# A change to a kernel

A Trainium2 kernel in raw Bass for eight cores. Each change is traced through the code before it is run; then its result is given, and at the end why.

## The inputs

From the reference program:

~~~python
kernel_name = 'mk_vit_tower_d1_tok_img2048_r4_9c4b92'
~~~

The reference program's inputs, by name, type and shape, before any split over the cores:

~~~text
x: float32 [16, 192, 64, 2]
L0_tok_log_dt: float32 [192]
L0_tok_B_ri: float32 [192, 64, 2]
L0_tok_inv_A_real: float32 [192, 64]
L0_tok_A_imag: float32 [192, 64]
L0_attn_qk_w: float32 [512, 512]
L0_attn_vg_w: float32 [1024, 512]
L0_attn_o_w: float32 [512, 512]
L0_attn_a_w: float32 [16, 512]
L0_attn_b_w: float32 [16, 512]
L0_attn_b_bias: float32 [16]
L0_attn_beta_bias: float32 [16]
L0_attn_A_log: float32 [16]
L0_attn_dt_bias: float32 [16]
L0_attn_q_conv_w: float32 [256, 1, 4]
L0_attn_k_conv_w: float32 [256, 1, 4]
L0_attn_v_conv_w: float32 [512, 1, 4]
L0_ffn_gate_up_packed: int32 [2816, 64]
L0_ffn_gate_up_scales: float16 [4, 2816]
L0_ffn_down_packed: int32 [512, 176]
L0_ffn_down_scales: float16 [11, 512]
~~~

## The kernel

This version passes the check below. Parts that the changes do not touch are left out, as marked.

~~~python
import math
from contextlib import ExitStack
import concourse.bass as bass
from concourse import mybir
F32 = mybir.dt.float32
F16 = mybir.dt.float16
F8 = mybir.dt.float8e4
I32 = mybir.dt.int32
ALU = mybir.AluOpType
ACT = mybir.ActivationFunctionType
X = mybir.AxisListType.X
CORES = 8
P = 128
B = 2
T = 192
C = 512
N = 64
H, DK, DV = 16, 16, 32
TC = P // B
NCH = T // TC
SUB = 16
NS = TC // SUB
HH, H8 = 2, 8
U = B * HH
KC = C // P
TAPS = 4
HIST = TAPS - 1
NM = 8
FF = 1408
KF = FF // P
DOWN_FIRST = 6
FG = 2 * FF
NA, NB = 16, 32
HT = T // 2
TP = 16
PC = TC // (2 * TP)
R_POWERS = ((1, 2), (2, 4), (3, 8), (4, 16))
L_POWERS = ((5, 1), (6, 2), (7, 4), (8, 8))
DVE_LEFTS = (1,)
SAMPLES = U * NS
PAIR, COLS = 2 * SUB, 3 * 2 * SUB
# ... lines 42 to 54 left out
UP_PIECES = 4
# ... lines 56 to 65 left out
CODE_LOADS = [10] * UP_PIECES + [9] + [2] * (KF - DOWN_TILES)
# ... lines 67 to 75 left out
def program(nc, ins, out):
    ctx = ExitStack()
    def sb(name, shape, dt=F32):
        return ctx.enter_context(nc.sbuf_tensor(name, shape, dt))
    def sem(name):
        return ctx.enter_context(nc.semaphore(name))
    def dram(name, shape):
        return nc.dram_tensor(name, shape, F32, kind="Internal").ap()
    with ctx:
        names = {"ident": P, "pairs": 2, "by_head": SPAN, "by_row": 4 * SPAN, "lower": 2 * SUB * SUB, "taps": NM * TAPS, "pair_bias": 3}
        consts = sb("consts", [P, sum(names.values())])
        ident, pairs, by_head, by_row, lower, taps, pair_bias = (
            consts[:, a - w:a] for a, w in ((sum(list(names.values())[:n + 1]), w) for n, w in enumerate(names.values())))
# ... lines 89 to 91 left out
        shift = sb("shift", [P, 2], I32)
        decay_rate = sb("decay_rate", [P, 1])
        wqkv, wg, wo = sb("wqkv", [P, KC, 2 * C]), sb("wg", [P, KC, C]), sb("wo", [P, KC, C])
        wab = sb("wab", [P, KC, 2 * H])
        wgu, wdn = sb("wgu", [P, KC, FG]), sb("wdn", [P, KF, C])
        work = sb("work", [P, KF * P + 4 * P + KC * P])
        hid = work[:, 0:KF * P].rearrange("p (m r) -> p m r", r=P)
        sg = work[:, KF * P:(KF + 4) * P].rearrange("p (k n) -> p k n", k=2)
# ... lines 100 to 107 stand in the diff
        stat = sb("stat", [P, NCH, 2, 16])
        cb, cv = sb("cb", [P, NM, B, HIST + TC]), sb("cv", [P, NM, P])
        ee, yy = sb("ee", [P, C]), sb("yy", [P, C])
        gate = sb("gate", [P, KC, P])
        arena = sb("arena", [P, SAMPLES * COLS + SAMPLES * 2 * PAIR])
        tpk = arena[:, 0:SAMPLES * COLS].rearrange("p (n x) -> p n x", x=COLS)
        kksb = arena[:, SAMPLES * COLS:].rearrange("p (n x) -> p n x", x=2 * PAIR)
        kq = sb("kq", [P, 2, SAMPLES, 2, PAIR])
        kt = sb("kt", [P, SAMPLES, PAIR])
        vt, vsb = sb("vt", [P, SAMPLES, DV]), sb("vsb", [P, 2, SAMPLES, DV])
        zz = sb("zz", [P, 2, SAMPLES, 2 * PAIR])
        kkp, zp = sb("kkp", [P, SUB, PAIR]), sb("zp", [P, 4, SUB])
        inv, inv_t = sb("inv", [P, 2, SUB]), sb("inv_t", [P, 2, SUB])
        mask_q = sb("mask_q", [P, SUB, SUB])
        gw = sb("gw", [P, 12, SUB])
        gp = sb("gp", [P, 2, 2 * SUB])
        dec = sb("dec", [P, SUB, SUB])
        am, tm = sb("am", [P, 17 * SUB]), sb("tm", [P, 17 * SUB])
        xm, prod = sb("xm", [P, 64]), ee
        zsb = am[0:2 * H, 0:P]
        pz = sb("pz", [P, SUB, PZ])
        pzh = sb("pzh", [P, 2, SAMPLES, PZ])
        state, carry, rr = sb("state", [P, U, DV]), sb("carry", [P, 3, U, DV]), sb("rr", [P, U, DV])
        osb, norms = sb("osb", [P, SAMPLES, DV]), sb("norms", [P, 3, SAMPLES])
# ... lines 132 to 135 left out
        xri = arena[:, 2120:2120 + 4 * HT].rearrange("p (r t b) -> p r t b", r=2, b=B)
        flat = wdn[:].rearrange("p k n -> p (k n)")
        def cut(q):
            k = q % 2
            if q < UP_PIECES:
                width, nib = UPW, flat[:, 3 * UPW + k * UPW:3 * UPW + (k + 1) * UPW]
# ... lines 142 to 148 stand in the diff
        ps = ctx.enter_context(nc.psum_tensor("ps", [P, 8, 512], F32))
        hd = dram("h_scratch", (NCH, TC, NA, B, NB))
        kkd = dram("kk_scratch", (NCH, SAMPLES, H8 // 2, SUB, 2, PAIR))
        pzd = dram("pz_scratch", (NCH, P, SUB, PZ))
        block = ctx.enter_context(nc.Block())
        def sems(prefix, names):
            return [sem(prefix + n) for n in names.split()]
# ... lines 156 to 162 stand in the diff
        l_sq, l_sum, l_in = sems("l_", "sq sum in")
        k_bd, k_gram, k_sb, k_out, k_in, k_t = sems("k_", "bd gram sb out in t")
        v_sb = sem("v_sb")
        p_z, p_e, p_one, p_ln, p_dif, p_dec, p_mask, p_pz, p_out, p_in = sems("p_", "z e one ln dif dec mask pz out in")
        r_sol, r_key, r_z, r_zp, r_ks, r_r, r_zk, r_s, r_o = sems("r_", "sol key z zp ks r zk s o")
        o_sq, o_on, o_g, o_att, o_res = sems("o_", "sq on g att res")
        f_xn, f_xTp, f_xT, f_gu, f_sg, f_hid, f_y, f_sy, f_res, f_out = sems("f_", "xn xTp xT gu sg hid y sy res out")
        dve_done, pool_done = sem("dve_done"), sem("pool_done")
        N_CONST = 2
        def sp_order(made, fetch, load, evacuate, pairwise, invert, samplewise, down):
# ... lines 173 to 176 left out
            made(0)
            fetch(0)
            evacuate(0)
# ... lines 180 to 183 left out
            made(1)
            invert(0)
            samplewise(0)
            fetch(1)
            load(4)
            evacuate(1)
            pairwise(1)
            made(2)
            fetch(2)
            invert(1)
            samplewise(1)
            evacuate(2)
# ... lines 196 to 198 left out
            down(0)
            down(1)
            down(2)
        def dve_order(rights, lefts, codes, normalise, take, decays, growth, spans, masks, flip, invert, start, resid, renew, output, gated, attend, hidden, down):
# ... lines 203 to 207 left out
            normalise(0)
            codes(1)
            rights(2)
            take(0, 0)
            decays(0)
            rights(3)
            growth(0)
            flip(0)
            spans(0)
            masks(0)
            take(0, 1)
            rights(4)
# ... lines 220 to 229 stand in the diff
            resid(0, 2)
            renew(0, 2)
            resid(0, 3)
            renew(0, 3)
            codes(7)
            output(0)
            gated(0)
            decays(1)
            take(1, 0)
            growth(1)
            attend(0)
            codes(3)
            spans(1)
# ... lines 243 to 249 left out
            take(1, 1)
            hidden(0, 4)
            start(1)
            normalise(2)
            resid(1, 0)
# ... lines 255 to 257 left out
            resid(1, 1)
            take(2, 0)
            renew(1, 1)
            resid(1, 2)
            renew(1, 2)
            resid(1, 3)
# ... lines 264 to 281 left out
            resid(2, 1)
            renew(2, 1)
            hidden(1, 3)
            resid(2, 2)
            renew(2, 2)
            resid(2, 3)
            renew(2, 3)
            output(2)
# ... lines 290 to 292 left out
            attend(2)
            hidden(2, 0)
            hidden(2, 1)
            down(1)
# ... lines 297 to 300 left out
            down(2)
        def pool_order(lefts, codes):
# ... lines 303 to 307 left out
            lefts(3)
            codes(6)
            lefts(4)
            lefts(5)
            codes(2)
# ... lines 313 to 321 stand in the diff
            fetch(0)
            normalise(0)
# ... lines 324 to 330 stand in the diff
            take(0, 1)
            decays(0)
            growth(0)
            half(2)
            sums(0)
# ... lines 336 to 345 stand in the diff
            start(0, 0)
            start(0, 1)
            half(4)
# ... lines 349 to 355 stand in the diff
            take(1, 1)
            act_qk(1)
            growth(1)
            expand(1)
            opened(1)
            attend(0)
            evacuate(1, 0)
            half(5)
            rotate(0)
            evacuate(1, 1)
            sums(1)
            spans(1)
# ... lines 368 to 372 left out
            act_v(1)
            solve(1)
            hidden(0, 5)
            start(1, 0)
            normalise(2)
            start(1, 1)
            turn(2)
            gates(2)
            take(2, 0)
            spread(2)
            act_qk(2)
            take(2, 1)
            expand(2)
            sums(2)
            decays(2)
            growth(2)
            output(1)
            evacuate(2, 0)
            spans(2)
            evacuate(2, 1)
            down(0)
            attend(1)
            rotate(1)
            hidden(1, 0)
            opened(2)
            hidden(1, 1)
            act_v(2)
            solve(2)
# ... lines 401 to 404 left out
            output(2)
            hidden(1, 4)
            hidden(1, 5)
            attend(2)
            rotate(2)
            down(1)
# ... lines 411 to 416 left out
            down(2)
        def pe_order(tok, normalise, project, ab, spread, opened, sums, gram, start, keys, parts, attend, rotate, hidden, down_first, down, warm):
            tok(0)
            tok(1)
            normalise(0)
            project(0, 0)
            ab(0)
# ... lines 424 to 430 stand in the diff
            tok(3)
            start(0, 0)
# ... lines 433 to 438 stand in the diff
            ab(1)
            keys(0, 2)
            parts(0, 2)
            keys(0, 3)
            parts(0, 3)
            project(1, 0)
            spread(1)
            project(1, 1)
            tok(5)
            attend(0)
            sums(1)
            opened(1)
            gram(1)
            rotate(0)
            hidden(0, 0)
            hidden(0, 1)
            keys(1, 0)
# ... lines 456 to 461 left out
            normalise(2)
# ... lines 463 to 465 left out
            keys(1, 1)
            spread(2)
            project(2, 1)
            parts(1, 1)
            sums(2)
            keys(1, 2)
# ... lines 472 to 488 left out
            keys(2, 1)
            parts(2, 1)
            keys(2, 2)
            parts(2, 2)
            hidden(1, 4)
            keys(2, 3)
# ... lines 495 to 497 left out
            attend(2)
            down(1)
            rotate(2)
# ... lines 501 to 507 left out
            down(2)
        def counted(order, names):
            before, passed = {}, dict.fromkeys(names, 0)
            def noting(name):
                def piece(*at_):
                    before[(name, *at_)] = dict(passed)
                    passed[name] += 1
                return piece
# ... lines 516 to 522 stand in the diff
            scale = cut(q)[1]
            if q < UP_PIECES:
                sides = lambda a: a.rearrange("p (a n) -> p a n", a=2)
                return [(sides(wgu[:, k, :])[:, :, q * UP_HALF:(q + 1) * UP_HALF], sides(value[:, k:4 * UPW:4]), sides(scale)) for k in range(KC)]
            if q == UP_PIECES:
                odd = cut(q)[0].bitcast(F8)
                return [(wdn[:, k, :], (odd if k % 2 else value)[:, k // 2:4 * C:4], scale) for k in range(DOWN_TILES)]
            return [(wdn[:, DOWN_TILES + q - UP_PIECES - 1, :], value[:, 3:4 * C:4], scale)]
        def decoded_before(engine, q):
            passed = DECODE[:DECODE.index(q) + 1]
            engine.wait_ge(dve_decoded, sum(DVE_TILES[p] for p in passed))
            engine.wait_ge(pool_decoded, sum(POOL_TILES[p] for p in passed))
        def sample(g, b, s):
            return (g * B + b) * NS + s
        def by_sample(a):
            return a.rearrange("p (g n h i) -> p g h n i", g=HH, h=2, i=SUB)
        def token_rows(g):
            return hsb[32 * g:32 * g + NA * B, :].rearrange("p (q l) -> p q l", l=NB)
        def token_major(c, b):
            return htok[b * TC:(b + 1) * TC, c, :].rearrange("t (a l) -> t a l", l=NB)
        units = [(g, b) for g in range(HH) for b in range(B)]
        quads = [slice(PAIR * k, PAIR * (k + 1)) for k in range(P // PAIR)]
        def conv_rows(m):
            if m < 4:
                return cv[:, m, :].rearrange("p (b t) -> p b t", b=B), lambda a: a
            there = by_sample(cv[:, 4:8, :].rearrange("p m r -> p (m r)"))[:, (m - 4) // 2, (m - 4) % 2]
            return there.rearrange("p (b s) i -> p b s i", b=B), lambda a: a.rearrange("p b (s i) -> p b s i", i=SUB)
# ... lines 550 to 554 left out
        def _(sp):
# ... lines 556 to 559 left out
            for dst, name in ((wqkv, "wqkv"), (wg, "wg"), (wo, "wo")):
                sp.dma_start(dst[:], ins[name].rearrange("(k p) n -> p k n", p=P)).then_inc(weights_in, 16)
            sp.dma_start(wab[:], ins["wab"].rearrange("(k p) n -> p k n", p=P)).then_inc(weights_in, 16)
            def load_codes(q):
# ... lines 564 to 567 left out
                if q < UP_PIECES:
                    cols = slice(q * UPW, (q + 1) * UPW)
                    for half in range(2):
                        sp.dma_start(words_[half * N:(half + 1) * N], ins["gup"][:, cols]).then_inc(code_in[q], 16)
# ... lines 572 to 574 left out
                elif q == UP_PIECES:
                    sp.wait_ge(a_h, NCH * PC)
                    sp.dma_start(words_[:, 0:C], ins["dnp"][0:P, :]).then_inc(code_in[q], 16)
                    for g in range(8):
                        sp.dma_start(scale[g * 16:g * 16 + 16, 0:C], ins["dns"][g:g + 1, :].to_broadcast([16, C])).then_inc(code_in[q], 16)
                else:
                    y = q - UP_PIECES - 1
                    rest = ins["dnp"][P + 16 * y:P + 16 * y + 16, :]
                    sp.dma_start(words_[:, 0:C], rest.unsqueeze(1).to_broadcast([16, 8, C])).then_inc(code_in[q], 16)
                    sp.dma_start(scale[:, 0:C], ins["dns"][8 + y:9 + y, :].to_broadcast([P, C])).then_inc(code_in[q], 16)
            def made(c):
                sp.wait_ge(a_hsb, 2 * c + 2)
                for g in range(4 if c else 2):
                    sp.dma_start(hd[c, g::4].rearrange("q a b l -> (a b) q l"), token_rows(g)).then_inc(a_hout, 16)
            def fetch(c):
                sp.wait_ge(a_hout, 16 * 4 * (c + 1))
                for b in range(B if c else 1):
                    sp.dma_start(token_major(c, b), hd[c, :, :, b, :]).then_inc(a_hin, 16)
            def evacuate(c):
                sp.wait_ge(k_sb, HH * (c + 1))
                for k, rows_ in enumerate(quads):
                    dst = kkd[c, :, k].rearrange("n j h x -> j n (h x)")
                    sp.dma_start(dst, kksb[rows_.start:rows_.start + SUB]).then_inc(k_out, 16)
# ... lines 598 to 605 left out
            def samplewise(c):
# ... lines 607 to 609 left out
                src = pzd[c].rearrange("(n h) i x -> (h i) n x", h=H8)
                sp.dma_start(pzh[:, c % 2], src).then_inc(p_in, 16)
            def down(c):
                sp.wait_ge(f_res, c + 1)
                for b in range(B):
                    sp.dma_start(out[b, c * TC:(c + 1) * TC, :], htok[b * TC:(b + 1) * TC, c, :]).then_inc(f_out, 16)
            sp_order(made, fetch, load_codes, evacuate, pairwise, invert, samplewise, down)
            sp.wait_ge(a_hout, 16 * 4 * NCH)
# ... lines 618 to 621 left out
        def _(dve):
            count = [0]
            def go(i):
                count[0] += 1
                i.then_inc(dve_done, 1)
            def settle():
                dve.wait_ge(dve_done, count[0])
# ... lines 629 to 638 stand in the diff
            k, r, bits = expw[0], expw[1], expw[2].bitcast(I32)
            def behind(n):
                dve.wait_ge(dve_done, count[0] - n)
                return dve
            halves_ = slice(0, HT), slice(HT, 2 * HT + 1)
# ... lines 644 to 711 left out
            def squares(k):
                lo, im = power_at(k), imaginary_at(k)
                both = powers[:, lo:im + 1:im - lo, :]
                dve.wait_ge(a_pow, k) if k else None
                go(behind(1).tensor_tensor(sq2, both, both, ALU.mult))
                dve.scalar_tensor_tensor(powers[:, imaginary_at(k + 1), :], powers[:, lo, :], 2.0, powers[:, im, :], ALU.mult, ALU.mult).then_inc(a_pow, 1)
# ... lines 718 to 748 left out
            fr4, fi4 = (a.unsqueeze(1).unsqueeze(3).to_broadcast([P, 2, HT, B]) for a in (fr, fi))
            x1, x2 = (arena[:, k * 4 * HT:(k + 1) * 4 * HT].rearrange("p (r t b) -> p r t b", r=2, b=B) for k in (0, 2))
# ... lines 751 to 755 left out
            dve.wait_ge(a_pow, 8)
            settle()
            dve.tensor_tensor(first[:, 0], x1[:, 0], x2[:, 0], ALU.subtract).then_inc(a_first, 1)
            dve.scalar_tensor_tensor(first[:, 1], x1[:, 1], -1.0, x2[:, 1], ALU.mult, ALU.subtract).then_inc(a_first, 1)
            dve.wait_ge(const_in, 16 * N_CONST)
            settle()
            dve.wait_ge(a_first, 2)
            dve.tensor_tensor(pair_bias[:, 1:2], pair_bias[:, 1:2], pair_bias[:, 2:3], ALU.add).then_inc(dve_set, 1)
# ... lines 764 to 770 stand in the diff
                    at_ = power_at(k)
                    full = [P, 2, TP, m]
                    old, new = right[:, :, :, 0:m], right[:, :, :, m:2 * m]
                    cross = ee[:, 0:2 * TP * m].rearrange("p (r t j) -> p r t j", r=2, j=m)
                    go(dve.tensor_tensor(new, old, powers[:, at_, cols].unsqueeze(1).unsqueeze(3).to_broadcast(full), ALU.mult))
                    step(dve.tensor_tensor(cross, right[:, ::-1, :, 0:m], powers[:, at_ + 1:at_ + 3, cols].unsqueeze(3).to_broadcast(full), ALU.mult))
                    last = dve.tensor_tensor(new, new, cross, ALU.add)
# ... lines 778 to 785 stand in the diff
                    full = [P, 2, TP, w]
                    old, new = left[:, :, :, 0:w], left[:, :, :, w:2 * w]
                    cross = ee[:, 0:2 * TP * w].rearrange("p (r t j) -> p r t j", r=2, j=w)
# ... lines 789 to 795 stand in the diff
                if q in UNPACK_AFTER:
                    decoded_before(dve, UNPACK_AFTER[q])
                def unpacking(part, spare):
# ... lines 799 to 805 stand in the diff
                    unpacking(src, spare).then_inc(unpacked, 1)
                else:
                    by = shift[:, 0:1] if q < UP_PIECES else shift[:, 1:2]
                    step(dve.tensor_scalar(nib, src, by, HIGH_NIBBLES, ALU.logical_shift_left, ALU.bitwise_and))
                    unpacking(nib, src).then_inc(unpacked, 1)
                dve.wait_ge(unpacked, DECODE.index(q) + 1)
                for tile, value, scale in coded(q)[POOL_TILES[q]:]:
                    dve.tensor_tensor(tile, value, scale, ALU.mult).then_inc(dve_decoded, 1)
            def rsqrt(y, v, t, by_row=False):
                step(dve.tensor_scalar(y.bitcast(I32), v.bitcast(I32), -0.5, RSQRT_BITS, ALU.mult, ALU.add))
# ... lines 816 to 824 left out
            def norm(c, w, src):
                st = stat[:, c, w]
                step(dve.bn_stats(st[:, 0:6], src))
# ... lines 828 to 835 left out
            def normalise(c):
                dve.wait_ge(a_hin, 16 * B * (c + 1))
                norm(c, 0, htok[:, c, :])
            def take(c, half):
                dve.wait_ge(b_tap, NM * c + 4 * half + 4)
                ms = range(4 * half, 4 * half + 4)
                for q in range(1, TAPS):
                    for m in ms:
                        there, like = conv_rows(m)
                        i = dve.scalar_tensor_tensor(there, like(cb[:, m, :, q:q + TC]), taps[:, m, q:q + 1], there, ALU.mult, ALU.add)
                        i.then_inc(b_conv, 1) if half == 0 and (q, m) == (TAPS - 1, ms[-1]) else go(i)
# ... lines 847 to 850 left out
                dve.wait_ge(b_vadd if half else b_conv, c + 1)
                dve.tensor_copy(cb[:, ms[0]:ms[-1] + 1, :, 0:HIST], cb[:, ms[0]:ms[-1] + 1, :, TC:TC + HIST]).then_inc(b_vhist if half else b_hist, 1)
            full = [P, SUB, SUB]
            def decays(c):
# ... lines 855 to 859 left out
            def growth(c):
# ... lines 861 to 866 left out
            def spans(c):
# ... lines 868 to 895 left out
            def invert(c):
# ... lines 897 to 903 left out
                turn = xm[:, 0:8].rearrange("p (g i) -> p g i", i=2)
# ... lines 905 to 933 left out
            def resid(c, s):
                n = NS * c + s
                here, by_unit, grown_k, _, decay = unit_parts(c, s)
                dve.wait_ge(p_in, 16 * (c + 1))
                dve.wait_ge(r_ks, n + 1)
                step(dve.tensor_tensor(carry[:, 0], by_unit(ps[:, 7, 0:P]), grown_k, ALU.mult))
                dve.wait_ge(v_sb, c + 1)
                dve.tensor_tensor(rr[:], carry[:, 0], vsb[:, c % 2, here, :], ALU.subtract).then_inc(r_r, 1)
                dve.wait_ge(r_s, n)
                step(dve.tensor_tensor(carry[:, 1], state[:], decay, ALU.mult))
            def renew(c, s):
# ... lines 945 to 947 left out
                dve.tensor_tensor(state[:], carry[:, 1], by_unit(ps[:, 3, 0:P]), ALU.subtract).then_inc(r_s, 1)
                step(dve.tensor_tensor(carry[:, 2], by_unit(ps[:, 3, P:2 * P]), grown_q, ALU.mult))
                dve.wait_ge(o_on, c)
                dve.tensor_tensor(osb[:, here, :], carry[:, 2], by_unit(ps[:, 3, 2 * P:3 * P]), ALU.subtract).then_inc(r_o, 1)
            def output(c):
                total, root, spare = norms[:, 0], norms[:, 1], norms[:, 2]
# ... lines 954 to 956 left out
                rsqrt(root, total, spare)
                step(dve.tensor_tensor(osb[:], osb[:], root.unsqueeze(2).to_broadcast([P, SAMPLES, DV]), ALU.mult))
                dve.transpose(yy[:], osb[:].rearrange("p n v -> p (n v)")).then_inc(o_on, 1)
            def gated(c):
# ... lines 961 to 965 left out
                for g in range(HH):
                    there, opened = (a[:, 2 * g:2 * g + 2, :].rearrange("p h (n i) -> p h n i", i=SUB) for a in (of, gate))
                    i = dve.tensor_tensor(there, by_sample(yy[:])[:, g], opened, ALU.mult)
                i.then_inc(o_g, 1)
            def attend(c):
                dve.wait_ge(o_att, c + 1)
                dve.tensor_tensor(htok[:, c, :], htok[:, c, :], ps[:, OUT_BANK[c], :], ALU.add).then_inc(o_res, 1)
                dve.wait_ge(o_res, c + 1)
                norm(c, 1, htok[:, c, :])
            def hidden(c, j):
# ... lines 976 to 979 left out
                dve.tensor_tensor(hid[:, m:m + w, :].rearrange("p m r -> p (m r)"), sg[:, n % 2, 0:w * P], ps[:, 4 + n % 2, 2 * P:(2 + w) * P], ALU.mult).then_inc(f_hid, 1)
            def down(c):
                st = stat[:, c, 1]
                dve.wait_ge(f_sy, c + 1)
                step(dve.tensor_scalar(st[:, 12:13], st[:, 12:13], 1.0 / C, EPS_Y / FP8_SCALE ** 4, ALU.mult, ALU.add))
                rsqrt(st[:, 13:14], st[:, 12:13], st[:, 14:15], True)
                dve.scalar_tensor_tensor(htok[:, c, :], ps[:, 6, :], st[:, 13:14], htok[:, c, :], ALU.mult, ALU.add).then_inc(f_res, 1)
# ... lines 987 to 993 stand in the diff
                i.then_inc(pool_done, 1)
            def settle():
                pool.wait_ge(pool_done, count[0])
            def step(i):
                go(i)
                settle()
            def lefts(i):
                cols = slice(i * TP, (i + 1) * TP)
# ... lines 1002 to 1008 stand in the diff
                    full = [P, 2, TP, w]
                    old, new = left[:, :, :, 0:w], left[:, :, :, w:2 * w]
                    real = powers[:, at_, cols].unsqueeze(1).unsqueeze(3).to_broadcast(full)
                    sides = powers[:, at_ + 1:at_ + 3, cols].unsqueeze(3).to_broadcast(full)
                    go(pool.tensor_tensor(new, old, real, ALU.mult))
                    if m < NA // 2:
                        cross = left_t[:].rearrange("p t a -> p (t a)")[:, 0:2 * TP * w].rearrange("p (r t j) -> p r t j", r=2, j=w)
                        step(pool.tensor_tensor(cross, left[:, ::-1, :, 0:w], sides, ALU.mult))
# ... lines 1017 to 1021 left out
                    pool.tensor_tensor(new[:, 1], new[:, 1], left_t[:], ALU.add).then_inc(a_left, 1)
            def codes(q):
                pool.wait_ge(unpacked, DECODE.index(q) + 1)
                if q == UP_PIECES:
# ... lines 1026 to 1030 left out
        def _(act):
            act.dma_start(cc[:, 0:3, :], ins["coef"]).then_inc(set_in, 16)
            act.wait_ge(sin_in, 1)
            act.activation(cc[:, 6:8, :], cc[:, 6:8, :], ACT.Sin).then_inc(sin_out, 1)
            act.wait_ge(a_pow, 4)
            act.activation(powers[:, 3:13:3, :], powers[:, 4:14:3, :], ACT.Copy, scale=-1.0).then_inc(a_neg, 1)
# ... lines 1037 to 1055 stand in the diff
                    act.dma_start(hd[c, g::4].rearrange("q a b l -> (a b) q l"), token_rows(g)).then_inc(a_hout, 16)
            def fetch(c):
                act.wait_ge(a_hout, 16 * 4 * (c + 1))
                act.dma_start(token_major(c, 1), hd[c, :, :, 1, :]).then_inc(a_hin, 16)
            def rows_used(*piece):
                n = before_act[piece]
                act.wait_ge(b_xTp, n["normalise"])
                act.wait_ge(l_sum, n["act_qk"])
                act.wait_ge(f_xTp, n["attend"])
                act.wait_ge(f_sy, n["down"])
            def normalise(c):
                st = stat[:, c, 0]
                act.wait_ge(n_scale, before_dve["normalise", c]["normalise"] + before_dve["normalise", c]["attend"] + 1)
                rows_used("normalise", c)
                act.activation(xn[:], htok[:, c, :], ACT.Identity, scale=st[:, 9:10], bias=st[:, 11:12]).then_inc(b_xn, 1)
            def turn(c):
# ... lines 1072 to 1075 left out
                act.activation(xT[:].rearrange("p k r -> p (k r)"), ps[:, 4, :], ACT.Copy).then_inc(b_xT, 1)
            def taken(c, half):
                ms = slice(4 * half, 4 * half + 4)
                act.wait_ge(b_qkv, 2 * c + half + 1)
                act.activation(cb[:, ms, :, HIST:], ps[:, 5 - half, :].rearrange("p (m b t) -> p m b t", m=4, b=B), ACT.Copy).then_inc(b_cb, 1)
                act.wait_ge(b_cb, 2 * c + half + 1)
                for m in range(4 * half, 4 * half + 4):
                    there, like = conv_rows(m)
                    act.activation(there, like(cb[:, m, :, 0:TC]), ACT.Copy, scale=taps[:, m, 0:1]).then_inc(b_tap, 1)
            def take(c, half):
                if half == 0:
# ... lines 1087 to 1094 left out
            def act_qk(c):
# ... lines 1096 to 1100 left out
            def expand(c):
# ... lines 1102 to 1104 left out
                for which in (1, 0):
                    src = cv[:, 2 * which:2 * which + 2, :].rearrange("p g (n i) -> p g n i", i=SUB)
                    for h in range(2):
                        dst = kq[:, c % 2, :, which, h * SUB:(h + 1) * SUB].rearrange("p (g n) i -> p g n i", g=HH)
                        act.activation(dst, src, ACT.Copy, scale=pairs[:, h:h + 1]).then_inc(k_bd, 1)
            def solve(c):
                act.wait_ge(p_in, 16 * (c + 1))
                act.wait_ge(r_z, HH * c)
                for h in range(2):
                    dst = tpk[:, :, 0:2 * PAIR].rearrange("p n (z x) -> p n z x", z=2)[:, :, :, h * SUB:(h + 1) * SUB]
                    src = pzh[:, c % 2, :, 0:2 * SUB].rearrange("p n (z x) -> p n z x", z=2)
                    act.activation(dst, src, ACT.Copy, scale=pairs[:, h:h + 1]).then_inc(r_sol, 1)
            def sums(c):
                act.wait_ge(l_sum, c + 1)
                act.wait_ge(p_mask, c)
                act.activation(zp[:, 2:4, :], ps[:, 5, 0:2 * SUB].rearrange("p (z i) -> p z i", z=2)[:, ::-1], ACT.Copy).then_inc(l_in, 1)
            def gates(c):
                act.wait_ge(b_ab, c + 1)
                act.wait_ge(p_pz, c)
                act.activation(zsb, ps[0:2 * H, 6, 0:P], ACT.Copy).then_inc(b_zsb, 1)
            def spread(c):
                act.wait_ge(b_zp, c + 1)
                act.wait_ge(p_z, c)
                act.activation(zp[:, 0:2, :], ps[:, 6, P:P + 2 * SUB].rearrange("p (z i) -> p z i", z=2), ACT.Copy).then_inc(b_zin, 1)
            def act_v(c):
                act.wait_ge(b_vadd, c + 1)
                if c >= 2:
                    act.wait_ge(r_r, NS * (c - 1))
                act.activation(vsb[:, c % 2], vt[:], ACT.Silu).then_inc(v_sb, 1)
            def opened(c):
                act.wait_ge(b_gp, c + 1)
                act.wait_ge(o_g, c)
                act.activation(gate[:].rearrange("p m r -> p (m r)"), ps[:, 6, :], ACT.Silu).then_inc(b_gate, 1)
            def decays(c):
                act.wait_ge(p_z, c + 1)
                act.activation(gw[:, 4:6, :], gw[:, 2:4, :], ACT.Exp).then_inc(p_e, 1)
            def growth(c):
                act.wait_ge(p_one, c + 1)
                act.activation(gw[:, 7, :], gw[:, 4, :], ACT.Ln).then_inc(p_ln, 1)
            def spans(c):
# ... lines 1145 to 1147 left out
                act.activation(gw[:, 9, :], gp[:, 0, SUB:], ACT.Exp).then_inc(p_dec, 1)
            def evacuate(c, g):
                act.wait_ge(k_out, 64 * c)
                act.wait_ge(k_gram, HH * c + g + 1)
                dst = kksb[:, g * B * NS:(g + 1) * B * NS, :].rearrange("p n (h q i) -> p n q h i", h=2, q=2)
                src = ps[:, 1 + g, :].rearrange("p (n q h i) -> p n q h i", q=2, h=2, i=SUB)
                for q in range(2):
                    i = act.activation(dst[:, :, q], src[:, :, q], ACT.Copy)
                i.then_inc(k_sb, 1)
            def start(c, g):
# ... lines 1158 to 1160 left out
                act.activation(zz[:, c % 2, g * B * NS:(g + 1) * B * NS, :].rearrange("p n x -> p (n x)"), ps[:, 1 + g, :], ACT.Copy).then_inc(r_zp, 1)
            def output(c):
# ... lines 1163 to 1165 left out
            def attend(c):
                st = stat[:, c, 1]
                act.wait_ge(n_scale, before_dve["attend", c]["normalise"] + before_dve["attend", c]["attend"] + 1)
                rows_used("attend", c)
                src = htok[:, c, :].rearrange("p (w k s) -> p k s w", k=KC, s=2)
                act.activation(xn[:].rearrange("p (k s w) -> p k s w", k=KC, s=2), src, ACT.Identity, scale=st[:, 9:10], bias=st[:, 11:12]).then_inc(f_xn, 1)
            def rotate(c):
                act.wait_ge(f_xTp, c + 1)
                act.wait_ge(f_gu, len(PAIRS) * c)
                act.activation(x2T[:].rearrange("p k r -> p (k r)"), ps[:, OUT_BANK[c], :], ACT.Copy).then_inc(f_xT, 1)
            def hidden(c, j):
# ... lines 1177 to 1179 left out
                if n >= 2:
                    act.wait_ge(f_hid, n - 1)
                act.activation(sg[:, n % 2, 0:w * P], ps[:, 4 + n % 2, 0:w * P], ACT.Silu, scale=FP8_SCALE).then_inc(f_sg, 1)
            def down(c):
                st = stat[:, c, 1]
# ... lines 1185 to 1191 stand in the diff
            pe.wait_ge(dve_set, 1)
            def emptied_4(*piece):
                n = before_pe[piece]
                pe.wait_ge(b_xT, n["normalise"])
                pe.wait_ge(b_cb, n["project"] // 2 * 2)
                if n["hidden"]:
                    pe.wait_ge(f_hid, (n["hidden"] + 1) // 2 * 2 - 1)
            def emptied_5(*piece):
                n = before_pe[piece]
                pe.wait_ge(l_in, n["sums"])
# ... lines 1202 to 1204 left out
            def emptied_6(*piece):
                n = before_pe[piece]
                pe.wait_ge(b_zsb, n["ab"])
                pe.wait_ge(b_zin, n["spread"])
                pe.wait_ge(b_gate, n["opened"])
                pe.wait_ge(o_res, min(n["attend"], IN_BANK_6))
                pe.wait_ge(f_xT, min(n["rotate"], IN_BANK_6))
                pe.wait_ge(f_res, n["down"])
            def emptied_for_attend(*piece):
# ... lines 1214 to 1216 left out
                else:
                    n = before_pe[piece]
                    pe.wait_ge(a_hsb, 2 * NCH)
                    pe.wait_ge(o_res, n["attend"])
                    pe.wait_ge(f_xT, n["rotate"])
            def transposed(dst, src, done):
                for k in range(KC):
                    i = pe.transpose(dst[:, k * P:(k + 1) * P], src[:, k * P:(k + 1) * P], ident)
                i.then_inc(done, 1)
            def product(dst, left, right, n=KC):
                for k in range(n):
# ... lines 1228 to 1242 stand in the diff
                emptied_4("normalise", c)
                transposed(ps[:, 4, :], xn[:], b_xTp)
            def project(c, half):
                pe.wait_ge(b_xT, c + 1)
                (emptied_4 if half else emptied_5)("project", c, half)
                if half == 0 and c == 0:
                    pe.wait_ge(weights_in, 16 * 4)
                for m in range(4 * half, 4 * half + 4):
                    i = product(ps[:, 5 - half, (m % 4) * P:(m % 4 + 1) * P], lambda k: wqkv[:, k, m * P:(m + 1) * P], lambda k: xT[:, k, :])
                i.then_inc(b_qkv, 1)
            def ab(c):
# ... lines 1254 to 1256 left out
                product(ps[0:2 * H, 6, 0:P], lambda k: wab[:, k, :], lambda k: xT[:, k, :]).then_inc(b_ab, 1)
            def spread(c):
                pe.wait_ge(b_zsb, c + 1)
                emptied_6("spread", c)
                for z in range(2):
                    for s in range(NS):
                        for u, (g, b) in enumerate(units):
                            i = pe.matmul(ps[32 * u:32 * u + 32, 6, P + z * SUB:P + (z + 1) * SUB], by_row[0:2 * H, 2 * z + g, EARLY - H8 * s:SPAN - H8 * s],
                                          zsb[:, b * TC + s * SUB:b * TC + (s + 1) * SUB], start=(s == 0), stop=(s == NS - 1))
                i.then_inc(b_zp, 1)
            def opened(c):
                emptied_6("opened", c)
                pe.wait_ge(weights_in, 16 * 4)
                pe.wait_ge(b_xT, c + 1)
                for m in range(KC):
                    i = product(ps[:, 6, m * P:(m + 1) * P], lambda k: wg[:, k, m * P:(m + 1) * P], lambda k: xT[:, k, :])
                i.then_inc(b_gp, 1)
            def sums(c):
                pe.wait_ge(l_sq, c + 1)
                emptied_5("sums", c)
                for s in range(NS):
                    for u, (g, b) in enumerate(units):
                        at_ = g * P + b * TC + s * SUB
                        src = sq[:].rearrange("p (z x) -> p z x", z=2)[:, :, at_:at_ + SUB]
                        i = pe.matmul(ps[32 * u:32 * u + 32, 5, 0:2 * SUB], by_head[:, EARLY - H8 * s:SPAN - H8 * s], src, start=(s == 0), stop=(s == NS - 1))
                i.then_inc(l_sum, 1)
            def gram(c):
# ... lines 1284 to 1286 left out
                for g in range(HH):
                    for b in range(B):
                        for s in range(NS):
                            for rows_ in quads:
                                n, at_ = sample(g, b, s), (b * NS + s) * 2 * PAIR
                                i = pe.matmul(ps[rows_.start:rows_.start + SUB, 1 + g, at_:at_ + 2 * PAIR], cv[rows_, 2 + g, b * TC + s * SUB:b * TC + (s + 1) * SUB],
                                              kq[rows_, c % 2, n].rearrange("p q x -> p (q x)"), start=True, stop=True)
                    i.then_inc(k_gram, 1)
            def start(c, g):
# ... lines 1296 to 1298 left out
                for at_ in range(B * NS):
                    n = g * B * NS + at_
                    for rows_ in quads:
                        i = pe.matmul(ps[rows_, 1 + g, at_ * 2 * PAIR:(at_ + 1) * 2 * PAIR], tpk[rows_, n, 0:PAIR], tpk[rows_, n, PAIR:], start=True, stop=True)
                i.then_inc(r_z, 1)
            def tiles(s):
                return [(u, u * NS + s, rows_) for u in range(U) for rows_ in quads]
            def keys(c, s):
# ... lines 1307 to 1312 stand in the diff
                pe.wait_ge(r_o, n)
                for u, at_, rows_ in tiles(s):
                    pe.matmul(ps[rows_, 3, P + u * DV:P + (u + 1) * DV], kq[rows_, c % 2, at_, 0], state[rows_, u], start=True, stop=True)
            def parts(c, s):
                n = NS * c + s
                pe.wait_ge(r_r, n + 1)
                pe.wait_ge(r_zp, HH * (c + 1))
                for first in (PAIR, 0):
                    for u, at_, rows_ in tiles(s):
                        to = (0 if first else 2 * P) + u * DV
                        i = pe.matmul(ps[rows_, 3, to:to + DV], zz[rows_, c % 2, at_, first:first + PAIR], rr[rows_, u], start=True, stop=True)
                i.then_inc(r_zk, 1)
            def warm(i):
                pe.wait_ge(r_r, before_pe["warm", i]["keys"])
                for _ in range(WARM):
                    pe.matmul(ps[:, 7, P:2 * P], ident, ident, start=True, stop=True)
            def attend(c):
                pe.wait_ge(o_g, c + 1)
                emptied_for_attend("attend", c)
                product(ps[:, OUT_BANK[c], :], lambda k: of[:, k, :], lambda k: wo[:, k, :]).then_inc(o_att, 1)
            def rotate(c):
                pe.wait_ge(f_xn, c + 1)
                emptied_for_attend("rotate", c)
                transposed(ps[:, OUT_BANK[c], :], xn[:], f_xTp)
            def hidden(c, j):
# ... lines 1338 to 1344 left out
                for a, first in enumerate((0, FF)):
# ... lines 1346 to 1356 left out
            def down(c):
# ... lines 1358 to 1409 left out
~~~

## The check

Each version is built for the chip and then run in the instruction-level simulator with its race detector on. The run must end, and the outputs must be finite and agree with the reference within bounds. A version can fail by a data race, a semaphore race, a deadlock, NaN or inf, wrong values, a read of memory that it has not written, or a refusal by the build. The simulator fills memory that was never written with NaN and refuses most reads of bytes that still belong to an earlier tile. The race detector takes semaphore waits and drains, with what follows from them, as order. Queue order serves between TensorE's matmuls and transposes, except in the row-tile case below; on another engine it does not order a compute instruction's write after an earlier compute instruction's read, whatever the distance. It also counts as data races, when nothing orders them, two engines on one PSUM bank and 32-partition quadrant, reads included; two matmuls from different row tiles of one tiling mode into one bank and quadrant; and two Pool instructions in which different Q7 cores both read or both write the same 16 partitions, the cores being counted from each operand's start partition. A wait on an engine's compute instruction covers its earlier compute instructions. Most reads of SBUF or PSUM bytes last written under another tensor's name are refused, padding included.

## Change 1, to the kernel above

~~~diff
--- before.py
+++ after.py
@@ -100,8 +100,7 @@
         x2T = work[:, (KF + 4) * P:].rearrange("p (k r) -> p k r", r=P)
         powers = sb("powers", [P, 26, HT])
         first = sb("first", [P, 2, HT, B])
-        right, left = sb("right", [P, 2, TP, NB]), sb("left", [P, 2, TP, NA * B])
-        padded = sb("padded", [P, 2, TP, 2, NB])
+        rights_, lefts_ = sb("right", [P, 2, 2, TP, NB]), sb("left", [P, 2, 2, TP, NA * B])
         left_t = sb("left_t", [P, TP, NA])
         htok, xn, xT = sb("htok", [P, NCH, C]), sb("xn", [P, C]), sb("xT", [P, KC, P])
         hsb, sq = sb("hsb", [P, C]), xn
@@ -142,7 +141,7 @@
                 code_, scale_ = flat[:, k * UPW:(k + 1) * UPW], flat[:, 2 * UPW + k * UPW // 2:2 * UPW + (k + 1) * UPW // 2]
             else:
                 width = C
-                own = padded[:].rearrange("p r t h l -> p (r t h l)") if q == UP_PIECES else work
+                own = rights_[:].rearrange("p k r t l -> p (k r t l)") if q == UP_PIECES else work
                 code_, scale_ = own[:, k * C:(k + 1) * C], own[:, 2 * C + k * C // 2:2 * C + (k + 1) * C // 2]
                 nib = own[:, 3 * C:4 * C]
             return code_.bitcast(I32), scale_.bitcast(F16), nib.bitcast(I32), width
@@ -156,7 +155,7 @@
         const_in, weights_in, exp_in, set_in, x_in, dve_set, sin_in, sin_out = sems("", "const_in weights_in exp_in set_in x_in dve_set sin_in sin_out")
         code_in = [sem("code_in%d" % q) for q in range(len(TILES))]
         unpacked, dve_decoded, pool_decoded = (sem(n) for n in ("unpacked", "dve_decoded", "pool_decoded"))
-        a_pow, a_neg, a_first, a_zero, a_right, a_left, a_pad, a_h, a_hsb, a_hout, a_hin = sems("a_", "pow neg first zero right left pad h hsb hout hin")
+        a_pow, a_neg, a_first, a_right, a_left, a_turn, a_h, a_hsb, a_hout, a_hin = sems("a_", "pow neg first right left turn h hsb hout hin")
         n_scale = sem("n_scale")
         b_xn, b_xTp, b_xT, b_qkv, b_cb, b_tap, b_conv, b_silu, b_hist, b_vadd, b_vhist = sems("b_", "xn xTp xT qkv cb tap conv silu hist vadd vhist")
         b_ab, b_zsb, b_zp, b_zin, b_gp, b_gate = sems("b_", "ab zsb zp zin gp gate")
@@ -220,10 +219,10 @@
             invert(0)
             codes(6)
             codes(2)
-            resid(0, 0)
             start(0)
             normalise(1)
             rights(5)
+            resid(0, 0)
             renew(0, 0)
             resid(0, 1)
             renew(0, 1)
@@ -313,9 +312,7 @@
             codes(7)
             codes(3)
             codes(4)
-        def act_order(pad, half, made, fetch, normalise, turn, take, act_qk, expand, solve, sums, gates, spread, act_v, opened, decays, growth, spans, evacuate, start, output, attend, rotate, hidden, down):
-            pad(0)
-            pad(1)
+        def act_order(half, made, fetch, normalise, turn, take, act_qk, expand, solve, sums, gates, spread, act_v, opened, decays, growth, spans, evacuate, start, output, attend, rotate, hidden, down):
             half(0)
             half(1)
             made(0)
@@ -324,7 +321,6 @@
             turn(0)
             take(0, 0)
             gates(0)
-            pad(2)
             spread(0)
             act_qk(0)
             expand(0)
@@ -336,10 +332,8 @@
             evacuate(0, 0)
             spans(0)
             evacuate(0, 1)
-            pad(3)
             act_v(0)
             half(3)
-            pad(4)
             opened(0)
             solve(0)
             normalise(1)
@@ -349,7 +343,6 @@
             turn(1)
             gates(1)
             output(0)
-            pad(5)
             spread(1)
             take(1, 0)
             decays(1)
@@ -424,7 +417,6 @@
             spread(0)
             project(0, 1)
             tok(2)
-            keys(0, 0)
             sums(0)
             opened(0)
             gram(0)
@@ -433,6 +425,7 @@
             start(0, 1)
             tok(4)
             normalise(1)
+            keys(0, 0)
             parts(0, 0)
             keys(0, 1)
             parts(0, 1)
@@ -516,7 +509,7 @@
             order(*(noting(name) for name in names))
             return before
         before_dve = counted(dve_order, ("rights", "lefts", "codes", "normalise", "take", "decays", "growth", "spans", "masks", "flip", "invert", "start", "resid", "renew", "output", "gated", "attend", "hidden", "down"))
-        before_act = counted(act_order, ("pad", "half", "made", "fetch", "normalise", "turn", "take", "act_qk", "expand", "solve", "sums", "gates", "spread", "act_v", "opened", "decays", "growth", "spans", "evacuate", "start", "output", "attend", "rotate", "hidden", "down"))
+        before_act = counted(act_order, ("half", "made", "fetch", "normalise", "turn", "take", "act_qk", "expand", "solve", "sums", "gates", "spread", "act_v", "opened", "decays", "growth", "spans", "evacuate", "start", "output", "attend", "rotate", "hidden", "down"))
         before_pe = counted(pe_order, ("tok", "normalise", "project", "ab", "spread", "opened", "sums", "gram", "start", "keys", "parts", "attend", "rotate", "hidden", "down_first", "down", "warm"))
         def coded(q):
             value = cut(q)[2].bitcast(F8)
@@ -629,10 +622,10 @@
             def step(i):
                 go(i)
                 settle()
-            for a in (cb[:, :, :, 0:HIST], state[:], gp[:], tm[:], ps[:, 1:3, :], right[:, 1, :, 0]):
+            for a in (cb[:, :, :, 0:HIST], state[:], gp[:], tm[:], ps[:, 1:3, :], rights_[:, :, 1, :, 0]):
                 go(dve.memset(a, 0.0))
             settle()
-            go(dve.memset(right[:, 0, :, 0], 1.0))
+            go(dve.memset(rights_[:, :, 0, :, 0], 1.0))
             step(dve.memset(tm[:, 0:256:17], 1.0))
             dve.wait_ge(exp_in, 16)
             ai, br, bi, ar, t1, t2, s_, c_, em, er, ei, t3, fr, fi = (cc[:, i, :] for i in range(14))
@@ -764,7 +757,9 @@
             dve.wait_ge(dve_set, 1)
             def rights(i):
                 cols = slice(i * TP, (i + 1) * TP)
-                dve.wait_ge(a_pad, 2 * i)
+                right = rights_[:, i % 2]
+                if i >= 2:
+                    dve.wait_ge(a_h, i - 1)
                 dve.wait_ge(a_neg, 1)
                 step(dve.tensor_copy(right[:, :, :, 1], powers[:, 0:2, cols]))
                 for k, m in R_POWERS:
@@ -778,8 +773,10 @@
                     last.then_inc(a_right, 1) if k == 4 else step(last)
             def lefts(i):
                 cols = slice(i * TP, (i + 1) * TP)
+                left = lefts_[:, i % 2]
                 dve.wait_ge(a_neg, 2)
-                dve.wait_ge(a_h, i)
+                if i >= 2:
+                    dve.wait_ge(a_h, i - 1)
                 step(dve.tensor_copy(left[:, :, :, 0:B], first[:, :, cols, :]))
                 for k, m in L_POWERS:
                     at_, w = power_at(k), m * B
@@ -789,7 +786,7 @@
                     go(dve.tensor_tensor(new, old, powers[:, at_, cols].unsqueeze(1).unsqueeze(3).to_broadcast(full), ALU.mult))
                     step(dve.tensor_tensor(cross, left[:, ::-1, :, 0:w], powers[:, at_ + 1:at_ + 3, cols].unsqueeze(3).to_broadcast(full), ALU.mult))
                     last = dve.tensor_tensor(new, new, cross, ALU.add)
-                    last.then_inc(a_left, 1) if k == 8 else step(last)
+                    last.then_inc(a_turn, 1) if k == 8 else step(last)
             def codes(q):
                 src, _, nib, _ = cut(q)
                 dve.wait_ge(code_in[q], 16 * CODE_LOADS[q])
@@ -799,7 +796,7 @@
                     step(dve.tensor_scalar(spare, part, MAGNITUDES, 2, ALU.bitwise_and, ALU.logical_shift_right))
                     return dve.scalar_tensor_tensor(part, part, SIGNS, spare, ALU.bitwise_and, ALU.bitwise_or)
                 if q == UP_PIECES:
-                    spare = padded[:].rearrange("p r t h l -> p (r t h l)")[:, C:2 * C].bitcast(I32)
+                    spare = rights_[:].rearrange("p k r t l -> p (k r t l)")[:, C:2 * C].bitcast(I32)
                     step(dve.tensor_scalar(nib, src, 4, HIGH_NIBBLES, ALU.logical_shift_left, ALU.bitwise_and))
                     step(dve.tensor_scalar(src, src, HIGH_NIBBLES, None, ALU.bitwise_and))
                     step(unpacking(nib, spare))
@@ -987,7 +984,6 @@
             dve_order(rights, lefts, codes, normalise, take, decays, growth, spans, masks, flip, invert, start, resid, renew, output, gated, attend, hidden, down)
         @block.gpsimd
         def _(pool):
-            pool.memset(padded[:], 0.0).then_inc(a_zero, 1)
             count = [0]
             def go(i):
                 count[0] += 1
@@ -1002,7 +998,9 @@
                 pool.wait_ge(a_first, 2)
                 pool.wait_ge(a_neg, 2)
                 pool.wait_ge(a_pow, 8)
-                pool.wait_ge(a_h, i)
+                left = lefts_[:, i % 2]
+                if i >= 2:
+                    pool.wait_ge(a_h, i - 1)
                 step(pool.tensor_copy(left[:, :, :, 0:B], first[:, :, cols, :]))
                 for k, m in L_POWERS:
                     at_, w = power_at(k), m * B
@@ -1037,19 +1035,13 @@
             act.wait_ge(a_pow, 8)
             act.activation(powers[:, 16:26:3, :], powers[:, 15:25:3, :], ACT.Copy, scale=-1.0).then_inc(a_neg, 1)
             act.wait_ge(const_in, 16 * N_CONST)
-            act.wait_ge(a_zero, 1)
-            def pad(i):
-                act.wait_ge(a_right, i + 1)
-                act.wait_ge(a_h, i)
-                for h in range(2):
-                    part = slice(h * N, (h + 1) * N)
-                    act.activation(padded[part, :, :, h, :], right[part], ACT.Copy).then_inc(a_pad, 1)
             def half(i):
                 act.wait_ge(a_h, i + 1)
                 act.wait_ge(a_hout, 16 * 4 * (i // PC))
-                part = slice(i % PC * 128, (i % PC + 1) * 128)
-                src, dst = (a.rearrange("p (h x) -> p h x", h=2)[:, :, part] for a in (ps[:, 0, :], hsb[:]))
-                act.activation(dst, src, ACT.Copy).then_inc(a_hsb, 1)
+                part = slice(i % PC * P, (i % PC + 1) * P)
+                for h in range(2):
+                    move = act.activation(hsb[:, 2 * P * h:2 * P * (h + 1)][:, part], ps[:, 7 * h, 2 * P:][:, part], ACT.Copy)
+                move.then_inc(a_hsb, 1)
             def made(c):
                 act.wait_ge(a_hsb, 2 * c + 2)
                 for g in range(2, 4):
@@ -1185,7 +1177,7 @@
                 act.wait_ge(f_y, c + 1)
                 rows_used("down", c)
                 act.activation(xn[:], ps[:, 6, :], ACT.Square, accum_out=st[:, 12:13]).then_inc(f_sy, 1)
-            act_order(pad, half, made, fetch, normalise, turn, take, act_qk, expand, solve, sums, gates, spread, act_v, opened, decays, growth, spans, evacuate, start, output, attend, rotate, hidden, down)
+            act_order(half, made, fetch, normalise, turn, take, act_qk, expand, solve, sums, gates, spread, act_v, opened, decays, growth, spans, evacuate, start, output, attend, rotate, hidden, down)
         @block.tensor
         def _(pe):
             pe.wait_ge(const_in, 16 * N_CONST)
@@ -1228,15 +1220,21 @@
                     i = pe.matmul(dst, left(k), right(k), start=(k == 0), stop=(k == n - 1))
                 return i
             def tok(i):
-                pe.wait_ge(a_zero, 1)
+                pe.wait_ge(a_right, i + 1)
                 pe.wait_ge(a_hsb, i)
-                pe.wait_ge(a_pad, 2 * i + 2)
-                pe.wait_ge(a_left, i + 1)
+                if before_pe["tok", i]["keys"]:
+                    pe.wait_ge(r_r, before_pe["tok", i]["keys"])
+                if i in DVE_LEFTS:
+                    pe.wait_ge(a_turn, 1 + DVE_LEFTS.index(i))
+                else:
+                    pe.wait_ge(a_left, i + 1 - sum(k < i for k in DVE_LEFTS))
                 for t in range(TP):
                     g, q = t % 4, i % PC * (TP // 4) + t // 4
-                    dst = ps[32 * g:32 * g + 32, 0, :].rearrange("p (h x) -> p h x", h=2)[:, :, q * NB:(q + 1) * NB]
-                    pe.matmul(dst, left[:, 0, t, :], padded[:, 0, t, :, :], start=True, stop=False)
-                    x = pe.matmul(dst, left[:, 1, t, :], padded[:, 1, t, :, :], start=False, stop=True)
+                    for r in range(2):
+                        for h in range(2):
+                            part = slice(h * N, (h + 1) * N)
+                            dst = ps[32 * g:32 * g + 32, 7 * h, 2 * P + q * NB:2 * P + (q + 1) * NB]
+                            x = pe.matmul(dst, lefts_[part, i % 2, r, t, :], rights_[part, i % 2, r, t, :], start=(r == 0), stop=(r == 1))
                 x.then_inc(a_h, 1)
             def normalise(c):
                 pe.wait_ge(b_xn, c + 1)
@@ -1307,6 +1305,7 @@
                 n = NS * c + s
                 pe.wait_ge(k_bd, 4 * (c + 1))
                 pe.wait_ge(r_s, n)
+                pe.wait_ge(a_hsb, before_pe["keys", c, s]["tok"])
                 for u, at_, rows_ in tiles(s):
                     i = pe.matmul(ps[rows_, 7, u * DV:(u + 1) * DV], kq[rows_, c % 2, at_, 1], state[rows_, u], start=True, stop=True)
                 i.then_inc(r_ks, 1)
~~~

### Trace

1. The hunks in order.
 - `right`, `left` and `padded` become `rights_` and `lefts_`, each with two slots.
 - `cut(4)` takes its bytes from `rights_`.
 - `a_zero` and `a_pad` go; `a_turn` comes.
 - In `dve_order`, `resid(0, 0)` moves behind `rights(5)`. In `pe_order`, `keys(0, 0)` moves behind `normalise(1)`. Every `pad` leaves ACT.
 - The DVE memsets cover both slots. `rights` and `lefts` wait `a_h >= i - 1` from i = 2. DVE lefts increment `a_turn`. The spare of `codes(4)` is in `rights_`.
 - Pool loses its memset, and its `lefts` uses slots.
 - `half` reads banks 0 and 7, columns 256 to 511.
 - `tok` issues 64-row matmuls into banks 0 and 7 with new waits, and `keys` gains an `a_hsb` wait.

2. Space and shapes. The old tensors held 1024 + 1024 + 2048 = 4096 floats per partition. The new ones hold 2048 + 2048, so nothing grows. `cut(4)` has k = 0: code 0:512, scale 1024:1280, nibble 1536:2048, spare 512:1024. All lie inside 2048. The semaphore string has ten names for ten targets.

3. Does the product stay the same? `padded` was block diagonal: partitions 0–63 fed columns of h = 0, 64–127 those of h = 1. Now h = 0 contracts `lefts_[0:64]` with `rights_[0:64]` and h = 1 contracts 64:128. A [64, 32] stationary and [64, 32] moving operand give 32 partitions by 32 columns. For i = 5, t = 15: g = 3, q = 1*4 + 3 = 7, columns 256+224 to 512. For i = 0, t = 0: quadrant 0, columns 256 to 288. `half(5)` reads part 128:256, that is columns 384 to 512, which is q = 4..7. The `hsb` destination is 256h + part, as before. Values agree.

4. Accumulation. The order is (r0,h0), (r0,h1), (r1,h0), (r1,h1). Per the Trainium skill's PSUM page, a starting matmul clears bits over its whole bank and quadrant. The two open groups sit in different banks, so neither start clears the other's bits. Row starts 0 and 64 and output starts 32g are on the array's 32-unit grid.

5. Do different row tiles meet in one bank? Inside `tok`, bank 0 gets only rows 0–63 and bank 7 only rows 64–127. `keys` writes bank 7 with 32-row tiles. The PE order is tok 0..4, keys(0,0..3), tok(5), keys(1,0). `keys(0,0)` waits `a_hsb >= 5`, so `half(4)` and hence tok(4) are done. tok(5) has four keys before it and waits `r_r >= 4`. keys(1,0) waits `a_hsb >= 6`. Both directions are fenced.

6. ACT now reads bank 7 in `half`, and DVE reads it in `resid`. `resid` reads only after `r_ks`, and `keys` ran after the half in question. half(5) follows tok(5), which waited for `r_r = 4`, an instruction behind the bank 7 read of resid(0,3). `warm` also writes bank 7 and waits only for `r_r`; the printed order from tok(0) to keys(1,0) has no warm, so any warm follows the `a_hsb >= 6` wait. Bank 7 has no unordered pair in the printed lines.

7. Slot reuse. rights(2) waits `a_h >= 1`: tok(0), the last reader of slot 0, is done. rights(3) waits 2 and rights(5) waits 4, meaning tok(3). Pool lefts(3) waits 2, so the DVE-written slot 1 was read by tok(1), which waited for `a_turn`. Column 0 (1 and 0) is set in both slots by the memsets, settled, and never rewritten by `R_POWERS`, whose writes start at column 2, nor by the copy into column 1.

8. Counters. Pool makes pieces 0, 2, 3, 4, 5. tok(0) waits `a_left >= 1`, tok(1) `a_turn >= 1`, tok(2) `a_left >= 3 - 1 = 2`, tok(5) `a_left >= 5`. Each semaphore has one incrementing engine, so no wait can be met by a foreign increment.

9. The removed `a_pad >= 2i` also ordered the last add of rights(i-1), which reads `cross` in `ee` and does not count in `dve_done`, before the next write of `ee`. Is that lost? rights(i) begins with `step(dve.tensor_copy(...))`, and waiting for that copy covers the earlier add. The copy itself writes the other slot. `lefts` begins the same way on DVE. On Pool, `step(pool.tensor_copy(...))` does the same for `left_t`.

10. Other orders pad carried. The memsets of `state`, `cb` and `ps[:, 1:3]` precede `a_right`, which tok waits for, so PE has them and ACT gets them through `a_h`. Removing `a_zero` leaves no reader, as `padded` is gone. Whether ACT touches `ee` in its left-out bodies, which rights(3..5) used to follow through pad, is not visible. PE `start(0, g)` rewrites banks 1 and 2 after ACT's evacuation; its waits are left out, and pad(3) used to sit in that path.

11. Deadlock? PE tok(2) needs rights(2), `half(1)` and Pool lefts(2). The last is placed in left-out lines. DVE rights(4) needs tok(2), and tok(3) needs half(2), which ACT issues after growth(0). ACT half(3) needs tok(3). PE start(0,*) needs solve(0), which follows half(3) on ACT. tok(4) needs rights(4) and half(3). DVE normalise(1) needs halves 2 and 3, and rights(5) needs tok(3). PE normalise(1) needs ACT normalise(1). keys(0,0) needs half(4), which on ACT follows start(0,1) and needs only tok(4). resid(0,0) then needs `r_ks = 1`. DVE start(0) already preceded normalise(1); its body is left out, but chunk 1 also runs start(1) before resid(1,0).

12. Later: tok(5) needs rights(5), issued before the resids, and `r_r = 4`, which parts(0,3) already needed. ACT attend(0) comes before half(5) and needs PE attend(0), behind tok(5). keys(1,0) needs half(5); rotate(0) and hidden(0,·) before it need ACT pieces that do not need keys(1,0). No cycle appears.

13. The load of piece 4 into `rights_` waits `a_h >= NCH * PC = 6`, so every tok read is finished, and every DVE write preceded them through `a_right`. The bytes carry the same tensor name. `half` still increments `a_hsb` once, on its second activation, which covers the first.

14. Weighing: no fault follows from the printed lines. The riskiest new access is the second half of `tok` in bank 7, shared with `keys` and `resid`; `pe.wait_ge(r_r, before_pe["tok", i]["keys"])` and `pe.wait_ge(a_hsb, before_pe["keys", c, s]["tok"])` close it. What remains is an order that pad used to carry into left-out bodies. The forecast is that the version passes.

Verdict before the run: it passes the check (chance of passing: 82 in 100).

### Result

The version passed the check.

## Why change 1 passed

A near version failed with a data race:

~~~text
PsumBankConflict: PSUM bank conflict (core 0): PE WRITE(ps) and the earlier Activation READ(ps) both use PSUM bank 0, partitions 0-31, and nothing orders them: the earlier instruction is Activation instruction #5 and engine PE is only synchronized with Activation instructions through #4.
Prior Instruction I-1844 : ACT Activation wait:S[a_hout]>=0 out=[dt.float32@hsb_set:[[512, 128], [256, 2], [1, 128]]] in=[dt.float32@ps_set+256:[[4096, 128], [3584, 2], [1, 128]], 0, 1, 0] func=ActivationFunctionType.Copy  update:S[a_hsb]++1
[cut]
~~~

From that version to this one:

~~~diff
--- before.py
+++ after.py
@@ -220,8 +220,8 @@
             codes(6)
             codes(2)
-            resid(0, 0)
             start(0)
             normalise(1)
             rights(5)
+            resid(0, 0)
             renew(0, 0)
             resid(0, 1)
@@ -418,5 +418,4 @@
             project(0, 1)
             tok(2)
-            keys(0, 0)
             sums(0)
             opened(0)
@@ -427,4 +426,5 @@
             tok(4)
             normalise(1)
+            keys(0, 0)
             parts(0, 0)
             keys(0, 1)
@@ -1040,5 +1040,7 @@
                 act.wait_ge(a_hout, 16 * 4 * (i // PC))
                 part = slice(i % PC * P, (i % PC + 1) * P)
-                act.activation(hsb[:].rearrange("p (h x) -> p h x", h=2)[:, :, part], ps[:, 0:8:7, 2 * P:][:, :, part], ACT.Copy).then_inc(a_hsb, 1)
+                for h in range(2):
+                    move = act.activation(hsb[:, 2 * P * h:2 * P * (h + 1)][:, part], ps[:, 7 * h, 2 * P:][:, part], ACT.Copy)
+                move.then_inc(a_hsb, 1)
             def made(c):
                 act.wait_ge(a_hsb, 2 * c + 2)
@@ -1220,6 +1222,7 @@
             def tok(i):
                 pe.wait_ge(a_right, i + 1)
-                if i >= 2:
-                    pe.wait_ge(a_hsb, i - 1)
+                pe.wait_ge(a_hsb, i)
+                if before_pe["tok", i]["keys"]:
+                    pe.wait_ge(r_r, before_pe["tok", i]["keys"])
                 if i in DVE_LEFTS:
                     pe.wait_ge(a_turn, 1 + DVE_LEFTS.index(i))
@@ -1303,4 +1306,5 @@
                 pe.wait_ge(k_bd, 4 * (c + 1))
                 pe.wait_ge(r_s, n)
+                pe.wait_ge(a_hsb, before_pe["keys", c, s]["tok"])
                 for u, at_, rows_ in tiles(s):
                     i = pe.matmul(ps[rows_, 7, u * DV:(u + 1) * DV], kq[rows_, c % 2, at_, 1], state[rows_, u], start=True, stop=True)
~~~

The tightest place is `tok` against `half`. Every `tok(i)` writes four quadrants of banks 0 and 7, and `half(i - 1)` reads all 128 partitions of both. The columns differ (piece 0 uses 256 to 384, piece 1 uses 384 to 512), but the check counts bank and quadrant. The Trainium skill's PSUM page states the same rule for a TensorE write against a ScalarE read. `pe.wait_ge(a_hsb, i)` makes PE wait for every earlier `half`, and `half` increments only on its second activation, which covers the first.

The near version had `if i >= 2:` over `pe.wait_ge(a_hsb, i - 1)`, so `tok(1)` had no such wait. The message's reader I-1844 waits `a_hout` >= 0 and reads from `ps_set+256`, with a stride of 3584 = 7 x 512. That fits `half(0)`; `half(1)` would start at 384. `tok(0)` comes before `half(0)` through `a_h`, and `tok(2)` waited for one `a_hsb`, so the unnamed PE write is in `tok(1)`.

The other added waits order `tok`, `half`, `keys` and `resid` in bank 7. That run stopped earlier, so their absence is not run. The moved `keys(0, 0)` and `resid(0, 0)` belong together: leaving `resid(0, 0)` ahead of `normalise(1)` on DVE would close a cycle through PE `normalise(1)` (not run).

On a chip. No chip run of this version is shown, and a pass in the simulator leaves that open.

The trace in hindsight. The forecast was right, but the place the near version broke was not closed. Step 5 looks at bank 0 only for the row tiles inside `tok`, and step 6 tests bank 7 only; the pair `tok(i)` and `half(i - 1)` in bank 0 is never examined, and step 14 names the `r_r` wait and the wait in `keys`, not `pe.wait_ge(a_hsb, i)`. Step 11 uses that wait only for deadlock. Step 11 is also false in that `half(4)` "needs only tok(4)": it also waits for `a_hout` >= 128, the stores of both `made(0)` and `made(1)`. That closes no cycle, since `made(1)` itself waits only for four `a_hsb` and DVE `normalise(1)` needs it already.

Step 8 is false in "Each semaphore has one incrementing engine": `a_hout` and `a_hin` gain from DMAs of both SP and ACT. It holds for `a_left` and `a_turn`.

Steps 3, 4, 5, 7 and 9 recount correctly. Steps 8, 10 and 11 rest partly on left-out lines: the Pool order, ACT's use of `ee`, and the waits of `start`. The pass settles those doubts for the checker.

To carry over. When successive pieces go to other columns of the same PSUM bank, check for each piece, the second one included, that the writer waits for the other engine's read of the piece just before it. Disjoint columns do not separate them.
